# A change to a kernel

A Trainium2 kernel in Tile. Each change is traced through the code before it is run; then its result is given, and at the end why.

## The kernel

This version passes the check below.

~~~python
import math
from contextlib import ExitStack
import numpy as np
import concourse.bass as bass
import concourse.tile as tile
from concourse import mybir
from concourse._compat import with_exitstack
from concourse.bass_types import dram_disjoint_views
from concourse.masks import make_identity, make_upper_triangular
F32 = mybir.dt.float32
I32 = mybir.dt.int32
BF16 = mybir.dt.bfloat16
AF = mybir.ActivationFunctionType
ALU = mybir.AluOpType
AX = mybir.AxisListType
PSUM = bass.MemoryType.PSUM
DRAM = bass.MemoryType.DRAM
P = 128
NHEAD = 16
HD = 32
EPS = 1e-5
CAPACITY_FACTOR = 1.25
G = 8
WAIT, PE, DVE = "wait", "pe", "dve"
def at_once(steps):
    while True:
        try:
            next(steps)
        except StopIteration as end:
            return end.value
class Block:
    def __init__(self, nc, tc, T, D, E, F):
        self.nc, self.tc = nc, tc
        self.T, self.D, self.E, self.F = T, D, E, F
        self.NT, self.KD, self.KF = T // P, D // P, F // P
        self.C = int(math.ceil(CAPACITY_FACTOR * T / E))
        self.NB = -(-self.C // P)
        self.last = self.C - (self.NB - 1) * P
        assert E * self.NB <= P and self.last * 2 == P and D % 2 == 0
        self.NS = self.NB * E * P
        self.copy = nc.scalar.copy
    def constants(self, pool, w_router):
        nc = self.nc
        self.ident = pool.tile([P, P], F32, name="ident")
        make_identity(nc, self.ident)
        self.before = pool.tile([P, P], F32, name="before")
        make_upper_triangular(nc, self.before, val=1.0, diag=False)
        self.ones = pool.tile([P, P], F32, name="ones")
        nc.vector.memset(self.ones, 1.0)
        self.rev = pool.tile([P, G, self.E], F32, name="rev")
        nc.gpsimd.iota(
            self.rev, pattern=[[0, G], [-1, self.E]], base=self.E, channel_multiplier=0,
            allow_small_or_imprecise_dtypes=True,
        )
        self.token = pool.tile([P, self.NT], F32, name="token")
        nc.gpsimd.iota(
            self.token, pattern=[[P, self.NT]], base=0, channel_multiplier=1,
            allow_small_or_imprecise_dtypes=True,
        )
        self.w_router = pool.tile([P, self.KD, self.E], F32, name="w_router")
        nc.sync.dma_start(self.w_router, w_router.rearrange("(k p) e -> p k e", p=P))
        self.fold = pool.tile([P, self.E], F32, name="fold")
        nc.vector.tensor_copy(self.fold, self.ident[:, 0 : self.E])
        for k in range(1, P // self.E):
            nc.vector.tensor_tensor(
                self.fold, self.fold, self.ident[:, k * self.E : (k + 1) * self.E], ALU.add
            )
        self.power = pool.tile([P, G], F32, name="power")
        nc.vector.memset(self.power, -0.5)
    def stats(self, pool, mv, x):
        st = pool.tile([P, 6], F32, tag="bnst", bufs=4, name="st")
        self.nc.vector.bn_stats(st, x)
        self.nc.vector.bn_aggr(mv, st)
    def normalizing(self, pool, mv):
        nc, G = self.nc, mv.shape[1]
        r, n, r2, n2 = (
            pool.tile([P, G], F32, tag=name, name=name) for name in ("rstd", "nmr", "r2", "n2")
        )
        nc.vector.tensor_scalar(r, mv[:, :, 1], EPS, None, ALU.add)
        nc.gpsimd.tensor_tensor(r, r, self.power[:, 0:G], ALU.pow)
        yield WAIT, 2
        nc.vector.scalar_tensor_tensor(n, mv[:, :, 0], -1.0, r, ALU.mult, ALU.mult)
        nc.vector.tensor_scalar(r2, r, 0.5, 1.0, ALU.mult, ALU.add)
        nc.vector.tensor_scalar(n2, n, 0.5, None, ALU.mult)
        return r, n, r2, n2
    def normalize(self, h, x, by, j):
        r, n, _, _ = by
        self.nc.scalar.activation(
            h, x, AF.Identity, bias=n[:, j : j + 1], scale=r[:, j : j + 1]
        )
    def normalize_(self, h, x, by, j):
        r, n, _, _ = by
        self.nc.vector.tensor_scalar(
            h, x, r[:, j : j + 1], n[:, j : j + 1], ALU.mult, ALU.add
        )
    def rest(self, out, x, by, j, at=slice(0, P)):
        _, _, r2, n2 = by
        self.nc.vector.tensor_scalar(
            out, x, r2[at, j : j + 1], n2[at, j : j + 1], ALU.mult, ALU.add
        )
    def transposed(self, psum, tag, out, x):
        tp = psum.tile([P, self.KD, P], F32, tag=tag, name="tp")
        for k in range(self.KD):
            self.nc.tensor.transpose(tp[:, k, :], x[:, k * P : (k + 1) * P], self.ident)
        self.copy(out, tp)
    def logits(self, hs, lg, pool, psum, tag, bufs=2):
        nc, E, KD = self.nc, self.E, self.KD
        xT = pool.tile([P, KD, 4 * P], F32, tag="xT", bufs=bufs, name="xT")
        j = 0
        for h in hs:
            if isinstance(h, tuple):
                yield h
                continue
            yield PE, 0.6
            self.transposed(psum, tag, xT[:, :, j * P : (j + 1) * P], h)
            j += 1
        yield WAIT, 1
        yield PE, 1.1
        pl = psum.tile([P, 4 * P], F32, tag=tag, name="pl")
        for k in range(KD):
            nc.tensor.matmul(
                pl[k * E : (k + 1) * E, :], self.w_router[:, k, :], xT[:, k, :],
                start=True, stop=True,
            )
        parts = pool.tile([P, 4 * P], F32, tag="parts", bufs=1, name="parts")
        self.copy(parts, pl)
        yield WAIT, 1
        yield PE, 1.8
        lp = psum.tile([P, 4, E], F32, tag=tag, name="lp")
        for j in range(4):
            nc.tensor.matmul(
                lp[:, j, :], parts[:, j * P : (j + 1) * P], self.fold, start=True, stop=True
            )
        self.copy(lg, lp)
        yield WAIT, 1
    def route(self, t0, lg, pool, psum, tag, carry, table):
        nc, E, C, G = self.nc, self.E, self.C, lg.shape[1]
        rev = self.rev[:, 0:G, :]
        def wide(name):
            return pool.tile([P, G, E], F32, tag=name, bufs=1, name=name)
        def narrow(name, dtype=F32):
            return pool.tile([P, G], dtype, tag=name, bufs=2, name=name)
        def over_e(x):
            return x.unsqueeze(2).to_broadcast([P, G, E])
        token = self.token[:, t0 : t0 + G]
        ex, oh = wide("ex"), wide("oh")
        mx, se, m = narrow("mx"), narrow("se"), narrow("m")
        row = pool.tile([P, G, 2], F32, tag="row", name="row")
        yield DVE, 1.5
        nc.vector.tensor_reduce(mx, lg, AX.X, ALU.max)
        nc.vector.tensor_tensor(ex, lg, over_e(mx), ALU.subtract)
        nc.scalar.activation(ex, ex, AF.Exp)
        nc.vector.tensor_tensor(lg, lg, over_e(mx), ALU.is_equal)
        nc.vector.tensor_tensor(lg, lg, rev, ALU.mult)
        yield DVE, 1.6
        nc.vector.tensor_reduce(m, lg, AX.X, ALU.max)
        nc.vector.tensor_tensor(oh, rev, over_e(m), ALU.is_equal)
        run = pool.tile([P, G + 1, E], F32, tag="run", bufs=2, name="run")
        nc.vector.tensor_copy(run[:, 0, :], carry)
        for j in range(G):
            nc.vector.tensor_tensor(run[:, j + 1, :], run[:, j, :], oh[:, j, :], ALU.add)
        yield WAIT, 1
        yield PE, 1.2
        pp = psum.tile([P, G, E], F32, tag=tag, name="pp")
        nc.tensor.matmul(
            pp.rearrange("p g e -> p (g e)"), self.before,
            oh.rearrange("p g e -> p (g e)"), start=True, stop=False,
        )
        nc.tensor.matmul(
            pp.rearrange("p g e -> p (g e)"), self.ones,
            run[:, 0:G, :].rearrange("p g e -> p (g e)"), start=False, stop=True,
        )
        nc.vector.tensor_tensor(lg, pp, oh, ALU.mult)
        yield DVE, 1.2
        nc.vector.tensor_reduce(se, ex, AX.X, ALU.add)
        nc.vector.reciprocal(se, se)
        nc.vector.tensor_scalar(row[:, :, 1], se, 0.5, None, ALU.mult)
        nc.vector.tensor_copy(row[:, :, 0], token)
        pos, ok, s, u = narrow("pos"), narrow("ok"), narrow("s"), narrow("u")
        slot = narrow("slot", I32)
        nc.vector.tensor_reduce(pos, lg, AX.X, ALU.add)
        yield DVE, 2.0
        nc.vector.scalar_tensor_tensor(s, m, float(-P), pos, ALU.mult, ALU.add)
        for i in range(1, self.NB):
            nc.vector.tensor_scalar(
                u, pos, float(i * P), float((E - 1) * P), ALU.is_ge, ALU.mult
            )
            nc.vector.tensor_tensor(s, s, u, ALU.add)
        nc.vector.tensor_scalar(ok, pos, float(C), None, ALU.is_lt)
        nc.vector.tensor_scalar(s, s, float(E * P - self.NS), None, ALU.add)
        nc.vector.tensor_tensor(s, s, token, ALU.subtract)
        nc.vector.tensor_tensor(s, s, ok, ALU.mult)
        nc.vector.tensor_tensor(s, s, token, ALU.add)
        nc.vector.tensor_scalar(slot, s, float(self.NS), None, ALU.add)
        for j in range(G):
            nc.gpsimd.indirect_dma_start(
                out=table[t0 + j],
                out_offset=bass.IndirectOffsetOnAxis(ap=slot[:, j : j + 1], axis=0),
                in_=row[:, j, :],
                in_offset=None,
            )
        return run[:, G, :]
    def experts(self, table, src, dst, w_gate, w_up, w_down):
        nc, tc, C, KD, KF, D, E, T = self.nc, self.tc, self.C, self.KD, self.KF, self.D, self.E, self.T
        NB, n, half = self.NB, self.last, self.D // 2
        parts = [(i, min(P, C - i)) for i in range(0, C, P)]
        wide = dram_disjoint_views(dst, E * NB)
        with (
            tc.tile_pool(name="et", bufs=1) as tp,
            tc.tile_pool(name="ew", bufs=2) as wp,
            tc.tile_pool(name="ea", bufs=2) as ap,
            tc.tile_pool(name="eps", bufs=2, space=PSUM) as ps,
        ):
            R = NB * E
            rows = tp.tile([R, P, 2], F32, name="slots")
            nc.sync.dma_start(rows, table[0 : self.NS, :].rearrange("(r s) c -> r s c", s=P))
            nc.vector.tensor_copy(rows[R - E : R, n:P, :], rows[R - E : R, 0:n, :])
            at = [tp.tile([P, R], F32, name=f"at{i}") for i in range(2)]
            for i in range(2):
                pt = ps.tile([P, R], F32, tag="tp", name="pt")
                nc.tensor.transpose(pt, rows[:, :, i], self.ident[:R, :R])
                nc.vector.tensor_copy(at[i], pt)
            ids, gates = at
            come, go = tp.tile([P, R], I32, name="come"), tp.tile([P, R], I32, name="go")
            nc.vector.tensor_scalar(come, ids, float(T - 1), None, ALU.min)
            nc.vector.tensor_copy(go[:, 0 : R - E], ids[:, 0 : R - E])
            for i in range(2):
                nc.vector.tensor_scalar(
                    go[i * n : (i + 1) * n, R - E : R], ids[i * n : (i + 1) * n, R - E : R],
                    2.0, float(i), ALU.mult, ALU.add,
                )
            for e in range(E):
                wg = wp.tile([P, KD, self.F], F32, tag="wg", name="wg")
                wu = wp.tile([P, KD, self.F], F32, tag="wu", name="wu")
                wd = wp.tile([P, KF, D], F32, tag="wd", name="wd")
                for t, w in ((wg, w_gate), (wu, w_up), (wd, w_down)):
                    nc.sync.dma_start(t, w[e].rearrange("(k p) f -> p k f", p=P))
                x = ap.tile([P, NB, D], F32, tag="x", name="x")
                mv = ap.tile([P, NB, 2], F32, tag="mv", name="mv")
                for i in range(NB):
                    nc.gpsimd.indirect_dma_start(
                        out=x[:, i, :], out_offset=None, in_=src,
                        in_offset=bass.IndirectOffsetOnAxis(
                            ap=come[:, i * E + e : i * E + e + 1], axis=0
                        ),
                    )
                    self.stats(ap, mv[:, i, :], x[:, i, :])
                by = at_once(self.normalizing(ap, mv))
                b = ap.tile([P, NB, D], F32, tag="b", name="b")
                for i in range(NB):
                    self.normalize(b[:, i, :], x[:, i, :], by, i)
                    if i < NB - 1:
                        self.rest(x[:, i, :], x[:, i, :], by, i)
                rest = ap.tile([P, half], F32, tag="rest", name="rest")
                for i in range(2):
                    p = slice(i * n, (i + 1) * n)
                    self.rest(
                        rest[p, :], x[p, NB - 1, i * half : (i + 1) * half], by, NB - 1, p
                    )
                bT = ap.tile([P, KD, C], F32, tag="bT", name="bT")
                for k in range(KD):
                    tp_ = ps.tile([P, C], F32, tag="tp", name="tp")
                    for i, (a, m) in enumerate(parts):
                        nc.tensor.transpose(
                            tp_[:, a : a + m], b[:m, i, k * P : (k + 1) * P],
                            self.ident[:m, :m],
                        )
                    nc.vector.tensor_copy(bT[:, k, :], tp_)
                a = ap.tile([P, KF, C], F32, tag="a", name="a")
                for f in range(KF):
                    gp = ps.tile([P, C], F32, tag="gp", name="gp")
                    up = ps.tile([P, C], F32, tag="up", name="up")
                    for acc, w in ((gp, wg), (up, wu)):
                        for k in range(KD):
                            nc.tensor.matmul(
                                acc, w[:, k, f * P : (f + 1) * P], bT[:, k, :],
                                start=(k == 0), stop=(k == KD - 1),
                            )
                    sg = ap.tile([P, C], F32, tag="sg", name="sg")
                    nc.scalar.activation(sg, gp, AF.Silu)
                    nc.vector.tensor_tensor(a[:, f, :], sg, up, ALU.mult)
                for i in range(NB):
                    yp = ps.tile([P, D], F32, tag="yp", name="yp")
                    ys = ap.tile([P, D], F32, tag="ys", bufs=3, name="ys")
                    gate = gates[:, i * E + e : i * E + e + 1]
                    index = go[:, i * E + e : i * E + e + 1]
                    to = wide[e * NB + i]
                    if i < NB - 1:
                        for f in range(KF):
                            nc.tensor.matmul(
                                yp, a[:, f, i * P : (i + 1) * P], wd[:, f, :],
                                start=(f == 0), stop=(f == KF - 1),
                            )
                        nc.vector.scalar_tensor_tensor(
                            ys, yp, gate, x[:, i, :], ALU.mult, ALU.add
                        )
                    else:
                        for f in range(KF):
                            for c in range(2):
                                nc.tensor.matmul(
                                    yp[c * n : (c + 1) * n, 0:half], a[:, f, i * P : C],
                                    wd[:, f, c * half : (c + 1) * half],
                                    start=(f == 0), stop=(f == KF - 1),
                                )
                        ys = ys[:, 0:half]
                        nc.vector.scalar_tensor_tensor(
                            ys, yp[:, 0:half], gate, rest, ALU.mult, ALU.add
                        )
                        to = to.rearrange("t (c d) -> (t c) d", c=2)
                    nc.gpsimd.indirect_dma_start(
                        out=to, out_offset=bass.IndirectOffsetOnAxis(ap=index, axis=0),
                        in_=ys, in_offset=None, bounds_check=to.shape[0] - 1, oob_is_err=False,
                    )
class Attention:
    SLOTS = 16
    def __init__(self, s, L, B, x1, x2, out, table, inverse, zero, weights, biases, cos, sin):
        self.s, self.nc, self.tc = s, s.nc, s.tc
        self.L, self.B, self.LT, self.KD = L, B, L // P, s.KD
        self.x1, self.x2, self.out, self.table, self.carry = x1, x2, out, table, zero
        self.inverse = inverse
        self.done = set()
        self.there = set()
        self.routed = 0
        self.weights, self.biases, self.cos, self.sin = weights, biases, cos, sin
        self.tasks, self.behind, self.half, self.now = [], [], None, 0
        self.credit = 0.0
        self.hT, self.w_qk, self.qk, self.v, self.oT = ({} for _ in range(5))
        self.mrow, self.over, self.mv, self.held = ({} for _ in range(4))
    def start(self, task, rank=2):
        entry = [task, None, 0, rank]
        self.queue(entry)
        self.advance(entry)
    def queue(self, entry):
        self.tasks.insert(sum(other[3] <= entry[3] for other in self.tasks), entry)
    def product(self):
        if entry := self.ready(PE):
            self.tasks.remove(entry)
            self.queue(entry)
            self.advance(entry)
    def advance(self, entry):
        try:
            kind, n = next(entry[0])
        except StopIteration:
            self.tasks.remove(entry)
            return
        entry[1:3] = (kind, self.now + n) if kind == WAIT else (kind, n)
    def ready(self, kind):
        for entry in self.tasks:
            if entry[1] == kind and (kind != WAIT or entry[2] <= self.now):
                return entry
        return None
    def step(self, share, most=2.4):
        self.credit = min(self.credit + share, max(share, most))
        for entry in list(self.tasks):
            while entry in self.tasks:
                if entry[1] == WAIT and entry[2] <= self.now:
                    self.advance(entry)
                elif entry[1] == DVE and self.credit >= entry[2]:
                    self.credit -= entry[2]
                    self.advance(entry)
                else:
                    break
    def finish(self):
        while self.tasks:
            self.now += 1
            self.step(100)
            while self.ready(PE):
                self.product()
    def group(self):
        try:
            next(self.half)
        except StopIteration:
            self.half = None
    def stage(self, top, sum_, fill, begin, whole=False):
        for i in range(self.SLOTS):
            self.now += 1
            prs = {}
            first, second = self.phases(top, sum_)
            self.phase(i, *first, prs)
            for rank, task in begin.get(i, ()):
                self.start(task, rank)
            self.step(1.3 if top else 4)
            if self.half:
                assert i not in fill
                self.group()
            elif i in fill:
                self.half = fill[i]()
                self.group()
                if whole:
                    self.group()
            if second:
                self.phase(i, *second, prs)
            self.last_sums()
            if sum_:
                self.behind.append((*sum_, i, prs))
            if not self.half:
                self.product()
            self.step(0.9)
    def phases(self, top, sum_):
        if top and sum_:
            x = self.now % 2
            return (
                ((top, [(0, 1 - x)]), (sum_, [(2, x)])),
                ((top, [(2, 2)]), (sum_, [(0, x)])),
            )
        both = [(pair, (2 * self.now + i) % 3) for i, pair in enumerate((0, 2))]
        return ((top, both) if top else (), (sum_, both) if sum_ else ()), None
    def last_sums(self):
        for args in self.behind:
            self.weighed(*args)
        self.behind = []
    def run(self):
        nc, tc = self.nc, self.tc
        F, KD = mybir.EngineType, self.KD
        with (
            tc.tile_pool(name="bw", bufs=1) as wp,
            tc.tile_pool(name="b", bufs=2) as pool,
            tc.tile_pool(name="bps", bufs=1, space=PSUM) as psum,
        ):
            self.pool, self.psum = pool, psum
            self.constants(wp)
            with tc.manual_schedule(engines={F.PE, F.Activation, F.DVE, F.Pool}):
                self.s.copy = nc.vector.tensor_copy
                self.load(2)
                for half in range(2):
                    self.start(self.prepare(0, half, 0))
                    self.finish()
                self.load_qk(0, 0)
                for f in self.project(0, 0):
                    at_once(f())
                    self.now += 1
                    self.step(100)
                self.finish()
                units = [(b, c) for b in range(self.B) for c in range(KD)]
                for i, (b, c) in enumerate(units):
                    self.stage(
                        (b, c), units[i - 1] if i else None, self.fill(b, c), self.begin(b, c),
                        whole=(i == 0),
                    )
                b = self.B - 1
                self.stage(
                    None, units[-1], dict(zip((9, 10, 11, 12), self.output(b, 0))),
                    {14: [(2, self.finished(b, 0))]}, whole=True,
                )
                self.last_sums()
                for f in self.output(b, 1):
                    at_once(f())
                    self.now += 1
                    self.step(100)
                self.start(self.finished(b, 1))
                self.finish()
                self.s.copy = nc.scalar.copy
    def begin(self, b, c):
        tasks = {}
        if c == 1:
            if b > 0:
                tasks[2] = [(0, self.loaded(3))]
            if b + 1 < self.B:
                tasks[3] = [(1, self.prepare(b + 1, 0, 3))]
        if c == 2:
            if b + 1 < self.B:
                tasks[2] = [(1, self.prepare(b + 1, 1, 4))]
            if b > 0:
                tasks[3] = [(2, self.finished(b - 1, 0))]
        if c == 3:
            if 0 < b < self.B - 1:
                tasks[2] = [(0, self.loaded(2))]
            if b > 0:
                tasks[3] = [(2, self.finished(b - 1, 1))]
        return tasks
    def fill(self, b, c):
        qk = self.project(*self.following(b, c))
        if b == c == 0:
            self.v_groups = self.values(0)
            v, self.v_groups = self.v_groups[:7], self.v_groups[7:]
            return dict(enumerate(qk + v))
        if c == 0:
            v, self.v_groups = self.v_groups[:4], self.v_groups[4:]
            return dict(zip((0, 2, 4, 6, 8, 10, 12, 14), qk + v))
        first, others = [], []
        if c == 1:
            first = self.v_groups
            self.o_groups = [f for half in range(2) for f in self.output(b - 1, half)] if b else []
        elif self.o_groups:
            first, self.o_groups = self.o_groups[:1], self.o_groups[1:]
        if c == 3:
            if b + 1 < self.B:
                self.v_groups = self.values(b + 1)
                others, self.v_groups = self.v_groups[:3], self.v_groups[3:]
        else:
            others, self.o_groups = self.o_groups[:3], self.o_groups[3:]
        return (
            dict(zip((0,), first)) | dict(zip((2, 4, 8, 12), qk)) | dict(zip((6, 10, 14), others))
        )
    def following(self, b, c):
        return (b, c + 1) if c + 1 < self.KD else (b + 1, 0)
    def constants(self, wp):
        nc, s, KD, L = self.nc, self.s, self.KD, self.L
        D = s.D
        bq, bk, bv, bo = self.biases
        self.cs = wp.tile([P, L], F32, name="cs")
        self.sn = wp.tile([P, L], F32, name="sn")
        nc.sync.dma_start(self.cs, self.cos)
        nc.sync.dma_start(self.sn, self.sin)
        self.bias = wp.tile([P, 3, KD], F32, name="bias")
        for i, a in enumerate((bq, bk, bv)):
            nc.sync.dma_start(self.bias[:, i, :], a)
        self.scale = 1.0 / math.sqrt(HD)
        nc.vector.tensor_scalar(
            self.bias[:, 0, :], self.bias[:, 0, :], self.scale, None, ALU.mult
        )
        self.ident16 = wp.tile([P, P], BF16, name="ident16")
        nc.vector.tensor_copy(self.ident16, s.ident)
        self.ones16 = wp.tile([P, P], BF16, name="ones16")
        nc.vector.memset(self.ones16, 1.0)
        self.pieces = [wp.tile([P, 4, 4, HD], BF16, name=f"pieces{i}") for i in range(2)]
        for t in self.pieces:
            nc.vector.memset(t, 0.0)
        self.junk = wp.tile([P, 512], F32, name="junk")
        bo_ = self.pool.tile([P, D], F32, tag="oT", bufs=9, name="bo")
        nc.sync.dma_start(bo_, bo.partition_broadcast(P))
        self.load(3)
        pb = self.psum.tile([P, D], F32, tag="m", name="pb")
        for k in range(KD):
            wide = self.pool.tile([P, P], F32, tag="wide", name="wide")
            nc.vector.tensor_copy(wide, self.bias[:, 2, k : k + 1].to_broadcast([P, P]))
            nc.tensor.matmul(
                pb, wide, self.w_vo[:, k, :], start=(k == 0), stop=(k == KD - 1)
            )
        nc.vector.tensor_tensor(bo_, bo_, pb, ALU.add)
        self.bo16 = wp.tile([P, D], BF16, name="bo16")
        nc.vector.memset(self.bo16, 0.0)
        piece = self.pool.tile([P, D], BF16, tag="piece", bufs=1, name="piece")
        for i in range(3):
            nc.vector.tensor_copy(piece, bo_)
            p = slice(i * 32, i * 32 + 1)
            nc.vector.tensor_copy(self.bo16[p, :], piece[p, :])
            nc.vector.tensor_tensor(bo_, bo_, piece, ALU.subtract)
    def load(self, which):
        self.w_vo = self.pool.tile([P, self.KD, self.s.D], F32, tag="wvo", bufs=1, name="wvo")
        self.nc.sync.dma_start(
            self.w_vo, self.weights[which].rearrange("(k p) e -> p k e", p=P)
        )
    def loaded(self, which):
        self.load(which)
        yield from ()
    def prepare(self, b, half, later):
        nc, s, pool, D = self.nc, self.s, self.pool, self.s.D
        while half and (b, 0) not in self.there:
            yield WAIT, 1
        xs = []
        for j in range(4):
            t = b * self.LT + half * 4 + j
            x = pool.tile([P, D], F32, tag="xt", bufs=4, name="xt")
            nc.sync.dma_start(x, self.x1[t * P : (t + 1) * P, :])
            xs.append(x)
        yield WAIT, 1
        since = self.now
        mv = pool.tile([P, 4, 2], F32, tag="mv", name="mv")
        for j, x in enumerate(xs):
            yield DVE, 0.9
            s.stats(pool, mv[:, j, :], x)
        yield DVE, 0.2
        by = yield from s.normalizing(pool, mv)
        yield WAIT, max(1, later + since - self.now)
        self.hT[b, half] = hT = pool.tile([P, self.KD, 4 * P], F32, tag="hT", bufs=3, name="hT")
        for j, x in enumerate(xs):
            yield DVE, 0.5
            s.normalize_(x, x, by, j)
            yield PE, 0.6
            s.transposed(self.psum, "m", hT[:, :, j * P : (j + 1) * P], x)
        self.there.add((b, half))
    def load_qk(self, b, c):
        w = self.pool.tile([P, 2, self.KD, P], F32, tag="wqk", name="wqk")
        for which in range(2):
            self.nc.sync.dma_start(
                w[:, which, :, :],
                self.weights[which][:, c * P : (c + 1) * P].rearrange("(k p) e -> p k e", p=P),
            )
        self.w_qk[b, c] = w
    def project(self, b, c):
        nc, pool, KD = self.nc, self.pool, self.KD
        if b == self.B:
            return []
        self.load_qk(*self.following(b, c))
        w = self.w_qk[b, c]
        self.qk[b, c] = dst = {}
        work = []
        for which, n in ((0, 0), (1, 0), (1, 1), (0, 1)):
            def group(n=n, which=which):
                assert (b, n) in self.there, (b, c, n)
                if n == 0:
                    name = "qk"[which]
                    dst[which] = pool.tile([P, self.L], F32, tag=name, bufs=3, name=name)
                acc = self.psum.tile([P, 512], F32, tag="m", name="pq")
                for k in range(KD):
                    if k == KD // 2:
                        yield
                    nc.tensor.matmul(
                        acc, w[:, which, k, :], self.hT[b, n][:, k, :],
                        start=(k == 0), stop=(k == KD - 1),
                    )
                self.start(self.rotated(dst[which], b, c, which, n, acc), rank=0)
            work.append(group)
        return work
    def rotated(self, dst, b, c, which, n, acc):
        nc, pool = self.nc, self.pool
        cols = slice(n * 512, (n + 1) * 512)
        raw = pool.tile([P, 512], F32, tag="raw", name="raw")
        rot = pool.tile([P, 512], F32, tag="rot", name="rot")
        nc.vector.tensor_scalar(
            raw, acc, self.scale if which == 0 else 1.0, self.bias[:, which, c : c + 1],
            ALU.mult, ALU.add,
        )
        half = HD // 2
        for h in range(P // HD):
            a, m, z = h * HD, h * HD + half, (h + 1) * HD
            nc.sync.dma_start(rot[a:m, :], raw[m:z, :])
            nc.sync.dma_start(rot[m:z, :], raw[a:m, :])
        yield WAIT, 1
        nc.gpsimd.tensor_tensor(raw, raw, self.cs[:, cols], ALU.mult)
        yield WAIT, 1
        yield DVE, 1.3
        nc.vector.tensor_tensor(rot, rot, self.sn[:, cols], ALU.mult)
        nc.vector.tensor_tensor(dst[:, cols], raw, rot, ALU.add)
        self.done.add((b, c, which, n))
    def values(self, b):
        nc, KD, D, LT = self.nc, self.KD, self.s.D, self.LT
        self.v[b] = {}
        work = []
        for t in range(LT):
            def group(t=t):
                v = self.pool.tile([P, D], F32, tag="v", bufs=12, name="v")
                acc = self.psum.tile([P, D], F32, tag="m", name="pv")
                hT, at = self.hT[b, t // 4], t % 4 * P
                for k in range(KD):
                    if k == KD // 2:
                        yield
                    nc.tensor.matmul(
                        acc, hT[:, k, at : at + P], self.w_vo[:, k, :],
                        start=(k == 0), stop=(k == KD - 1),
                    )
                nc.vector.tensor_copy(v, acc)
                self.v[b][t] = v
            work.append(group)
        return work
    def phase(self, i, tops, sums, prs):
        nc, pool, psum = self.nc, self.pool, self.psum
        heads = [slice(h * HD, (h + 1) * HD) for h in range(4)]
        def tile(name, place):
            return psum.tile([P, 2, 512], F32, tag=f"s{place}", name=name)
        if sums:
            unit, sums = sums
            q, k = self.qk[unit][0], self.qk[unit][1]
            n, t = divmod(i, self.LT)
            row = self.mrow[(*unit, n)]
            sums = [(pair, tile("sb", place)) for pair, place in sums]
            for pair, sb in sums:
                for h in range(2):
                    at = (pair + h) * HD
                    nc.tensor.matmul(
                        sb[:, h, :], self.ones16[at : at + 3, :], row[at : at + 3, :],
                        start=True, stop=False,
                    )
        if tops:
            top, tops = tops
            qa, ka = self.qk[top][0], self.qk[top][1]
            g, rest = divmod(i, 8)
            m, j = divmod(rest, 4)
            assert {(*top, 0, g), (*top, 1, m)} <= self.done, (top, i, self.done, self.tasks)
            if rest == tops[0][0] == 0:
                self.held = {
                    name: pool.tile([P, 2, 4, 4], F32, tag=name, name=name)
                    for name in ("nm", "total")
                }
            nm, se = (self.held[name] for name in ("nm", "total"))
            tops = [(pair, tile("sa", place)) for pair, place in tops]
            for pair, sa in tops:
                for h in range(2):
                    at = heads[pair + h]
                    nc.tensor.matmul(
                        sa[:, h, :], qa[at, (g * 4 + j) * P : (g * 4 + j + 1) * P],
                        ka[at, m * 512 : (m + 1) * 512], start=True, stop=True,
                    )
        for pair, sb in sums:
            for h in range(2):
                at = heads[pair + h]
                nc.tensor.matmul(
                    sb[:, h, :], k[at, t * P : (t + 1) * P], q[at, n * 512 : (n + 1) * 512],
                    start=False, stop=True,
                )
            prs[pair] = pr = pool.tile([P, 2, 512], F32, tag="pr", bufs=4, name="pr")
            nc.scalar.activation(pr, sb, AF.Exp)
        for pair, sa in tops:
            nc.vector.tensor_reduce(
                nm[:, m, j, pair : pair + 2], sa, AX.X, ALU.max, negate=True
            )
            for h in range(pair, pair + 2):
                nc.scalar.activation(
                    self.junk, sa[:, h - pair, :], AF.Exp, bias=nm[:, m, j, h : h + 1],
                    accum_out=se[:, m, j, h : h + 1],
                )
            if rest == 7 and pair == 2:
                self.start(self.rows_of(*top, g, nm, se), rank=0)
    def rows_of(self, b, c, g, nm, se):
        nc, pool = self.nc, self.pool
        yield WAIT, 1
        yield DVE, 0.4
        m = pool.tile([P, 4, 4], F32, tag="top", name="top")
        away = pool.tile([P, 2, 4, 4], F32, tag="away", name="away")
        nc.vector.tensor_tensor(m, nm[:, 0, :, :], nm[:, 1, :, :], ALU.min)
        for n in range(2):
            nc.vector.tensor_tensor(away[:, n, :, :], m, nm[:, n, :, :], ALU.subtract)
        nc.scalar.activation(away, away, AF.Exp)
        yield WAIT, 1
        yield DVE, 1.6
        nc.vector.tensor_tensor(se, se, away, ALU.mult)
        over = pool.tile([P, 4, 4], F32, tag="sum", name="sum")
        nc.vector.tensor_tensor(over, se[:, 0, :, :], se[:, 1, :, :], ALU.add)
        nc.vector.reciprocal(over, over)
        p = self.pieces[g]
        for i in range(3):
            nc.vector.tensor_copy(p[:, :, :, i], m)
            if i < 2:
                nc.vector.tensor_tensor(m, m, p[:, :, :, i], ALU.subtract)
        yield WAIT, 1
        yield PE, 0.7
        bank = self.psum.tile([P, 512], F32, tag="m", name="tp16")
        tp = bank[:, 0:256].bitcast(BF16).rearrange("p (t q) -> p t q", t=4)
        for t in range(4):
            nc.tensor.transpose(
                tp[:, t, :], p[:, t, :, :].rearrange("p h d -> p (h d)"), self.ident16
            )
        nc.tensor.transpose(
            bank[0:16, 256:384], over.rearrange("p t h -> p (t h)"), self.s.ident
        )
        self.mrow[b, c, g] = row = pool.tile([P, 512], BF16, tag="mrow", bufs=4, name="mrow")
        nc.vector.tensor_copy(row, tp.rearrange("p t q -> p (t q)"))
        few = pool.tile([16, P], F32, tag="few", name="few")
        nc.vector.tensor_copy(few, bank[0:16, 256:384])
        kept = self.inverse[g]
        nc.sync.dma_start(kept.rearrange("h (t q) -> t h q", q=P), few)
        self.over[b, c, g] = d = pool.tile([P, 512], F32, tag="d", bufs=3, name="d")
        for h in range(4):
            nc.sync.dma_start(
                d[h * HD : (h + 1) * HD, :], kept[h : h + 1, :].partition_broadcast(HD)
            )
    def weighed(self, b, c, i, prs):
        nc, LT = self.nc, self.LT
        n, t = divmod(i, LT)
        if t == 0:
            self.po = self.psum.tile([P, 512], F32, tag="po", name="po")
        for h in range(4):
            at = h * HD
            nc.tensor.matmul(
                self.po[at : at + HD, :], self.v[b][t][:, c * P + at : c * P + at + HD],
                prs[h // 2 * 2][:, h % 2, :], start=(t == 0), stop=(t == LT - 1),
            )
        if t == LT - 1:
            self.oT[b, c, n] = oT = self.pool.tile([P, 512], F32, tag="oT", bufs=9, name="oT")
            nc.vector.tensor_tensor(oT, self.po, self.over[b, c, n], ALU.mult)
    def output(self, b, half):
        nc, pool, KD, D = self.nc, self.pool, self.KD, self.s.D
        work = []
        for j in range(4):
            def group(j=j):
                if j == 0:
                    self.mv[b, half] = pool.tile([P, 4, 2], F32, tag="mv3", name="mv3")
                t = b * self.LT + half * 4 + j
                x = pool.tile([P, D], F32, tag="xr", name="xr")
                nc.sync.dma_start(x, self.x1[t * P : (t + 1) * P, :])
                acc = self.psum.tile([P, D], F32, tag="m", name="px")
                nc.tensor.matmul(acc, self.ones16, self.bo16, start=True, stop=False)
                for c in range(KD):
                    if c == KD // 2:
                        yield
                    nc.tensor.matmul(
                        acc, self.oT[b, c, half][:, j * P : (j + 1) * P], self.w_vo[:, c, :],
                        start=False, stop=(c == KD - 1),
                    )
                nc.vector.tensor_tensor(x, x, acc, ALU.add)
                nc.sync.dma_start(self.x2[t * P : (t + 1) * P, :], x)
                self.start(self.measured(self.mv[b, half][:, j, :], x), rank=1)
            work.append(group)
        return work
    def measured(self, mv, x):
        yield DVE, 0.9
        self.s.stats(self.pool, mv, x)
    def finished(self, b, half):
        nc, s, pool, D = self.nc, self.s, self.pool, self.s.D
        while self.routed < b * 2 + half:
            yield WAIT, 1
        yield DVE, 0.2
        by = yield from s.normalizing(pool, self.mv[b, half])
        first = b * self.LT + half * 4
        def fetch(j):
            x = pool.tile([P, D], F32, tag="h3", bufs=3, name="h3")
            nc.sync.dma_start(x, self.x2[(first + j) * P : (first + j + 1) * P, :])
            return x
        xs = [fetch(0)]
        yield WAIT, 2
        def rows():
            for j in range(4):
                if j < 3:
                    xs.append(fetch(j + 1))
                yield from left(j)
                yield xs[j]
        def left(j):
            yield DVE, 1.0
            rest = pool.tile([P, D], F32, tag="rs", name="rs")
            s.rest(rest, xs[j], by, j)
            nc.sync.dma_start(self.out[(first + j) * P : (first + j + 1) * P, :], rest)
            s.normalize_(xs[j], xs[j], by, j)
        lg = pool.tile([P, 4, s.E], F32, tag="lg", name="lg")
        yield from s.logits(rows(), lg, pool, self.psum, "m", bufs=1)
        self.carry = yield from s.route(
            first, lg, pool, self.psum, "m", self.carry, self.table
        )
        self.routed += 1
@with_exitstack
def tile_macaron(
    ctx: ExitStack, tc: tile.TileContext, x, wqT, wkT, wvT, woT, bq, bk, bv, bo,
    w_router, w_gate, w_up, w_down, cos, sin, out,
):
    nc = tc.nc
    B, L, D = x.shape
    E, _, F = w_gate.shape
    T = B * L
    s = Block(nc, tc, T, D, E, F)
    NT, NG = s.NT, s.NT // G
    dram = ctx.enter_context(tc.tile_pool(name="dram", bufs=1, space=DRAM))
    x1 = dram.tile([T, D], F32, name="x1")
    x2 = dram.tile([T, D], F32, name="x2")
    tables = [dram.tile([s.NS + T, 2], F32, name=f"table{i}") for i in range(2)]
    inverse = [dram.tile([P // HD, 512], F32, name=f"inverse{i}") for i in range(2)]
    const = ctx.enter_context(tc.tile_pool(name="const", bufs=1))
    s.constants(const, w_router)
    zero = const.tile([P, E], F32, name="zero")
    nc.vector.memset(zero, 0.0)
    xf = x.rearrange("b l d -> (b l) d")
    of = out.rearrange("b l d -> (b l) d")
    with (
        tc.tile_pool(name="a", bufs=3) as pool,
        tc.tile_pool(name="aps", bufs=6, space=PSUM) as psum,
    ):
        none = pool.tile([P, s.NS // P, 2], F32, tag="none", bufs=1, name="none")
        nc.vector.memset(none[:, :, 0], float(T))
        nc.vector.memset(none[:, :, 1], 0.0)
        for table in tables:
            nc.scalar.dma_start(
                table[0 : s.NS, :].rearrange("(p r) c -> p r c", p=P), none
            )
        views = dram_disjoint_views(tables[0], NT)
        carry = zero
        for g in range(NG):
            rows = slice(g * G * P, (g + 1) * G * P)
            xg = pool.tile([P, G, D], F32, tag="xg", name="xg")
            hg = pool.tile([P, G, D], F32, tag="hg", name="hg")
            mv = pool.tile([P, G, 2], F32, tag="mv", name="mv")
            nc.sync.dma_start(xg, xf[rows, :].rearrange("(j p) d -> p j d", p=P))
            for j in range(G):
                s.stats(pool, mv[:, j, :], xg[:, j, :])
            by = at_once(s.normalizing(pool, mv))
            for j in range(G):
                s.normalize(hg[:, j, :], xg[:, j, :], by, j)
                s.rest(xg[:, j, :], xg[:, j, :], by, j)
            nc.sync.dma_start(x1[rows, :].rearrange("(j p) d -> p j d", p=P), xg)
            lg = pool.tile([P, G, E], F32, tag="lg", name="lg")
            for j in range(0, G, 4):
                at_once(s.logits(
                    [hg[:, j + i, :] for i in range(4)], lg[:, j : j + 4, :], pool, psum, "ps"
                ))
            carry = at_once(s.route(g * G, lg, pool, psum, "ps", carry, views))
    s.experts(tables[0], xf, x1, w_gate, w_up, w_down)
    Attention(
        s, L, B, x1, x2, of, dram_disjoint_views(tables[1], NT), inverse, zero,
        (wqT, wkT, wvT, woT), (bq, bk, bv, bo), cos, sin,
    ).run()
    s.experts(tables[1], x2, of, w_gate, w_up, w_down)
def rope(L):
    f = np.float32
    inv = f(1.0) / np.power(f(10000.0), np.arange(0, HD, 2, dtype=f) / f(HD))
    freqs = inv[:, None] * np.arange(L, dtype=f)[None, :]
    c, s = np.cos(freqs).astype(f), np.sin(freqs).astype(f)
    return np.tile(np.concatenate([c, c]), (P // HD, 1)), np.tile(
        np.concatenate([-s, s]), (P // HD, 1)
    )
def kernel(**inputs):
    import concourse.bacc as bacc
    from concourse.bass_utils import run_bass_kernel_spmd
    i = {k: np.asarray(v) for k, v in inputs.items()}
    x = i["L0_attn_x"]
    cos, sin = rope(x.shape[1])
    given = {"x": x}
    given |= {f"w{n}T": i[f"L0_attn_W{n}"].T for n in "qkvo"}
    given |= {f"b{n}": i[f"L0_attn_b{n}"].reshape(-1, P).T for n in "qkv"}
    given |= {"bo": i["L0_attn_bo"]}
    given |= {n: i[f"L0_ffn_{n}"] for n in ("w_router", "w_gate", "w_up", "w_down")}
    given |= {"cos": cos, "sin": sin}
    nc = bacc.Bacc("TRN2", target_bir_lowering=False, num_devices=1)
    arrays, args = {}, {}
    for name, a in given.items():
        a = np.ascontiguousarray(a)
        arrays[f"in_{name}"] = a
        args[name] = nc.dram_tensor(
            f"in_{name}", a.shape, mybir.dt.from_np(a.dtype), kind="ExternalInput"
        ).ap()
    out = nc.dram_tensor("out", x.shape, F32, kind="ExternalOutput").ap()
    with tile.TileContext(nc) as tc:
        tile_macaron(tc, **args, out=out)
    r = run_bass_kernel_spmd(nc, [arrays], core_ids=[0])
    return r.results[0]["out"]
~~~

## The check

Each version is built for the chip and then run in the instruction-level simulator with its race detector on. The run must end, and the outputs must be finite and agree with the reference within bounds. A version can fail by a data race, a semaphore race, a deadlock, NaN or inf, wrong values, a read of memory that it has not written, or a refusal by the build. The simulator fills memory that was never written with NaN and refuses most reads of bytes that still belong to an earlier tile. Tile gives a tile its slot at its first write; tiles of one tag take their slots in the order in which the code first writes them, while other ready work may be reordered; a deadlock over slots is found when the kernel is built. The race detector takes semaphore waits and drains, with what follows from them, as order. Queue order serves between TensorE's matmuls and transposes, except in the row-tile case below; on another engine it does not order a compute instruction's write after an earlier compute instruction's read, whatever the distance. It also counts as data races, when nothing orders them, two engines on one PSUM bank and 32-partition quadrant, reads included; two matmuls from different row tiles of one tiling mode into one bank and quadrant; and two Pool instructions in which different Q7 cores both read or both write the same 16 partitions, the cores being counted from each operand's start partition. A wait on an engine's compute instruction covers its earlier compute instructions. Most reads of SBUF or PSUM bytes last written under another tensor's name are refused, padding included.

## Change 1, to the kernel above

~~~diff
--- before.py
+++ after.py
@@ -200,7 +200,14 @@
                 in_offset=None,
             )
         return run[:, G, :]
-    def experts(self, table, src, dst, w_gate, w_up, w_down):
+    def lengths(self, pool, psum, counts):
+        nc, E = self.nc, self.E
+        pc = psum.tile([P, E], F32, tag="tp", name="pc")
+        nc.tensor.matmul(pc, self.ones, counts, start=True, stop=True)
+        arm = pool.tile([P, E], I32, name="arm")
+        nc.vector.tensor_scalar(arm, pc, float(self.C - self.last), None, ALU.is_gt)
+        return arm
+    def experts(self, table, counts, src, dst, w_gate, w_up, w_down):
         nc, tc, C, KD, KF, D, E, T = self.nc, self.tc, self.C, self.KD, self.KF, self.D, self.E, self.T
         NB, n, half = self.NB, self.last, self.D // 2
         parts = [(i, min(P, C - i)) for i in range(0, C, P)]
@@ -229,7 +236,9 @@
                     go[i * n : (i + 1) * n, R - E : R], ids[i * n : (i + 1) * n, R - E : R],
                     2.0, float(i), ALU.mult, ALU.add,
                 )
+            arm = self.lengths(tp, ps, counts)
             for e in range(E):
+                which = nc.tensor.value_load(arm[0:1, e : e + 1], min_val=0, max_val=1)
                 wg = wp.tile([P, KD, self.F], F32, tag="wg", name="wg")
                 wu = wp.tile([P, KD, self.F], F32, tag="wu", name="wu")
                 wd = wp.tile([P, KF, D], F32, tag="wd", name="wd")
@@ -270,12 +279,14 @@
                 for f in range(KF):
                     gp = ps.tile([P, C], F32, tag="gp", name="gp")
                     up = ps.tile([P, C], F32, tag="up", name="up")
-                    for acc, w in ((gp, wg), (up, wu)):
-                        for k in range(KD):
-                            nc.tensor.matmul(
-                                acc, w[:, k, f * P : (f + 1) * P], bT[:, k, :],
-                                start=(k == 0), stop=(k == KD - 1),
-                            )
+                    for branch in tc.Switch({mybir.EngineType.PE: which}, 2):
+                        N = (C - n, C)[branch]
+                        for acc, w in ((gp, wg), (up, wu)):
+                            for k in range(KD):
+                                nc.tensor.matmul(
+                                    acc[:, 0:N], w[:, k, f * P : (f + 1) * P], bT[:, k, 0:N],
+                                    start=(k == 0), stop=(k == KD - 1),
+                                )
                     sg = ap.tile([P, C], F32, tag="sg", name="sg")
                     nc.scalar.activation(sg, gp, AF.Silu)
                     nc.vector.tensor_tensor(a[:, f, :], sg, up, ALU.mult)
@@ -298,7 +309,8 @@
                         for f in range(KF):
                             for c in range(2):
                                 nc.tensor.matmul(
-                                    yp[c * n : (c + 1) * n, 0:half], a[:, f, i * P : C],
+                                    yp[c * n : (c + 1) * n, 0:half],
+                                    a[:, f, i * P : C],
                                     wd[:, f, c * half : (c + 1) * half],
                                     start=(f == 0), stop=(f == KF - 1),
                                 )
@@ -313,11 +325,12 @@
                     )
 class Attention:
     SLOTS = 16
-    def __init__(self, s, L, B, x1, x2, out, table, inverse, zero, weights, biases, cos, sin):
+    def __init__(self, s, L, B, x1, x2, out, table, inverse, zero, counts, weights, biases, cos,
+                 sin):
         self.s, self.nc, self.tc = s, s.nc, s.tc
         self.L, self.B, self.LT, self.KD = L, B, L // P, s.KD
         self.x1, self.x2, self.out, self.table, self.carry = x1, x2, out, table, zero
-        self.inverse = inverse
+        self.inverse, self.counts = inverse, counts
         self.done = set()
         self.there = set()
         self.routed = 0
@@ -449,6 +462,7 @@
                     self.step(100)
                 self.start(self.finished(b, 1))
                 self.finish()
+                nc.vector.tensor_copy(self.counts, self.carry)
                 self.s.copy = nc.scalar.copy
     def begin(self, b, c):
         tasks = {}
@@ -837,6 +851,7 @@
     s.constants(const, w_router)
     zero = const.tile([P, E], F32, name="zero")
     nc.vector.memset(zero, 0.0)
+    counts = const.tile([P, E], F32, name="counts")
     xf = x.rearrange("b l d -> (b l) d")
     of = out.rearrange("b l d -> (b l) d")
     with (
@@ -871,12 +886,13 @@
                     [hg[:, j + i, :] for i in range(4)], lg[:, j : j + 4, :], pool, psum, "ps"
                 ))
             carry = at_once(s.route(g * G, lg, pool, psum, "ps", carry, views))
-    s.experts(tables[0], xf, x1, w_gate, w_up, w_down)
+        nc.vector.tensor_copy(counts, carry)
+    s.experts(tables[0], counts, xf, x1, w_gate, w_up, w_down)
     Attention(
-        s, L, B, x1, x2, of, dram_disjoint_views(tables[1], NT), inverse, zero,
+        s, L, B, x1, x2, of, dram_disjoint_views(tables[1], NT), inverse, zero, counts,
         (wqT, wkT, wvT, woT), (bq, bk, bv, bo), cos, sin,
     ).run()
-    s.experts(tables[1], x2, of, w_gate, w_up, w_down)
+    s.experts(tables[1], counts, x2, of, w_gate, w_up, w_down)
 def rope(L):
     f = np.float32
     inv = f(1.0) / np.power(f(10000.0), np.arange(0, HD, 2, dtype=f) / f(HD))
~~~

### Trace

1. The hunks in the diff's order.
   - `lengths`: a new PSUM tile `pc` [128, E] on tag "tp", one fp32 matmul of `self.ones` by `counts`, and a new I32 tile `arm` written by VectorE.
   - `experts` signature: takes `counts`.
   - Before and in the expert loop: `arm` is built once, and TensorE loads `arm[0:1, e]` into a register per expert.
   - Gate/up matmuls: they move into a two-way `tc.Switch` on PE and write `acc[:, 0:N]`, with N = `(C - n, C)[branch]`.
   - Down matmul: a line break only.
   - `Attention`: stores `counts`, and copies `self.carry` into it at the end of `run`.
   - `tile_macaron`: new const tile `counts`, a copy from `carry` inside the first pool's block, and the new arguments.

2. Sizes. `pl[k * E : (k + 1) * E, :]` is a matmul output that starts at partition k·E. The Trainium skill's TensorE page allows starts at 0/32/64/96. `parts` copies all 128 partitions of `pl`, so KD·E = 128 fits these lines, which with D = 512 (one bank for `yp`) gives KD = 4 and E = 32. L is 1024, as 16 slots split by `divmod(i, self.LT)` into two halves. C is ceil(1.25·B·1024/32) = 40·B. The assertion wants a remainder of 64 in the last block and 32·NB ≤ 128. B = 8 gives C = 320, NB = 3, n = 64, T = 8192. So C - n = 256.

3. Is `counts` right? `run[:, 0, :]` is the carry, and each `run[:, j + 1, :]` adds `oh[:, j, :]`. After the last group, `carry` on partition p holds the number of that partition's tokens sent to each expert. The all-ones matmul sums the partitions, so every row of `pc` holds the full count per expert, in exact small integers. The first copy stands inside the `with` of pool "a", so `carry` is alive. The second stands after `self.finish()`, when `finished(7, 1)` has set the last carry. Both writers use the name `counts` before its reads. Closed.

4. Are the new operands legal? `pc` is 32 fp32 columns, 128 bytes, in one bank. VectorE reads that PSUM tile and writes I32 to SBUF, which is allowed. `arm[0:1, e : e + 1]` is an SBUF element, and the register takes 0 or 1, within `min_val` and `max_val`. Tag "tp" has two slots and `pt` used both; `pc` reuses the first after its copy into `at[0]`, so no cycle arises. Banks: tp, gp, up, yp at two each make 8, unchanged. `arm` and `counts` add 128 bytes of content each per partition; growth is small.

5. Does the second write of `counts` collide with the first `experts` call? The PE matmul of the first call reads it, and the DVE copy comes much later in `run`. Tile tracks the write after the read, and the const tile is one tracked object. Closed.

6. Are the two branches sound as accumulation groups? Each trip writes `gp` with k = 0 as start and k = 3 as stop, then `up` likewise in another bank. Start covers the same columns 0:N as the later three. In branch 1, N = 320 covers the whole tile. In branch 0, N = 256, and every matmul writes columns 0 to 255 only. The groups inside that range are correct.

7. Who writes columns 256 to 319 of `gp` and `up` in branch 0? After the switch the code runs `nc.scalar.activation(sg, gp, AF.Silu)`, whose input is the whole [128, 320], and `nc.vector.tensor_tensor(a[:, f, :], sg, up, ALU.mult)`, which reads the whole of `up`. Nothing outside the switch writes these tiles: no memset and no other matmul. For f = 0, a new `gp` takes a slot whose last 64 columns hold nothing written for this tile. For f = 1 the other slot is the same, and f = 2 comes back to the first slot as a new tile. The 64 columns are either never written, or left by an earlier `gp`, an earlier pool's tile, or an earlier expert. `first_mm` does not help either: the skill's PSUM page says it clears bits over the bank and leaves unwritten bytes with their old data.

8. Could branch 0 never be taken? Each token with a unique first maximum gives one one-hot entry: `m` is the largest `rev` among the maxima, so `oh` has exactly one 1. The counts therefore sum to 8192 over 32 experts, a mean of exactly 256. `arm` is 1 only for a count above 256, and all 32 counts above 256 would sum to at least 8224. So at least one expert has arm 0 in every call, whatever the data; with spread counts, about half would.

9. Is the garbage harmless in the result? With count ≤ 256 every slot of the last block is empty, its ids are T = 8192, and `go` is 16384 or 16385. The scatter's bound is `to.shape[0] - 1` = 16383, so these rows are dropped. In the down matmul, `a[:, f, 256:320]` is the stationary operand and its columns map to output rows c·64 to c·64+63 of `yp` alone, so valid blocks are not touched. The output would be right on silicon with finite leftovers. That closes wrong values, but not the read itself, since the check refuses bytes of an earlier tile at the ScalarE read, before any dropping.

10. Races from the switch? Only PE branches; ScalarE and VectorE wait for the tiles after it. Both arms contain the same number of matmuls on the same two banks. No second engine enters the banks inside. The printed lines show no unordered pair.

11. Weighing. The read of `gp[:, 256:320]` by the Silu activation is certain for the first expert with at most 256 tokens, in the first `experts` call, and is met before anything else. If the bank part was never written, it would hold NaN, but that is still the same unwritten read. The forecast is a refusal of the read of unwritten or stale PSUM bytes.

Verdict before the run: it reads memory that it has not written, or goes out of bounds (chance of passing: 4 in 100).

### Result

The version read memory that it had not written, or went out of bounds.

~~~text
RuntimeError: Attempt to read data for psum tensor gp_1840 (id: 112) accessed memory that's potentially conflicting with
  - tp_1632 (line 102, id: 100)
~~~

## Trying a fix

Step 7 found this fault. The read tensor `gp_1840` is the tile whose columns 256 to 319 branch 0 leaves unwritten; `tp_1632`, line 102, is the earlier tile of `transposed` still holding bytes there. `up` has the same gap, so both tails get a write outside the switch.

~~~diff
--- before.py
+++ after.py
@@ -280,4 +280,6 @@
                     gp = ps.tile([P, C], F32, tag="gp", name="gp")
                     up = ps.tile([P, C], F32, tag="up", name="up")
+                    for acc in (gp, up):
+                        nc.vector.memset(acc[:, C - n : C], 0.0)
                     for branch in tc.Switch({mybir.EngineType.PE: which}, 2):
                         N = (C - n, C)[branch]
~~~

Both tails now belong to `gp` and `up` in either branch: branch 0 leaves zeros, and branch 1 overwrites them through its start matmul. No tile or bank is added. The new risk is VectorE and TensorE in one bank; Tile should order the memset before the matmuls, even those on columns 0 to 255. A fault in the switch or the second `experts` call could still be hidden, but nothing printed points to one. Chance of passing: 85 in 100.

The patched version passed the check.

The run confirms that writing both tails outside the switch satisfies the check; it was not run on a chip. The patch cures the fault for the check and keeps the narrowed matmuls. The matmuls on each tile now wait for a VectorE `memset`, in branch 1 too, where they overwrite its zeros. The code shows no other tile with this gap. The `up` hunk was not tested alone.

## Why change 1 failed

The rule is the check's: it refuses most reads of bytes that still belong to an earlier tile, this one included. Before the change each k = 0 matmul wrote all C columns of `acc`, so the full-width reads were covered. The unwritten columns reach only the last block's rows, which the short branch drops by the scatter bound. The code thus suggests that a chip's output would be unharmed; not run.

On a chip. Only the checker objects to this; by the code and the pages no harm to the result on a chip follows (not run).

The trace in hindsight. The forecast was right. Step 7 decided it, with step 8 showing that the short branch must be taken whenever counts sum to T over E experts with mean `C - n`. The shapes E = 32, B = 8, C = 320 were derived from the code's lines and its assertion, not printed; the argument does not need the exact values beyond C - n being the mean. Step 7 left the owner of the bytes open; the message names a "tp" tile. Step 10's statements that both arms contain the same number of matmuls on the same two banks, and that no second engine enters those banks inside, hold by the code. The first result did not test its conclusion about order; the patched version, with its `memset` before the switch, passed with the race detector on.

To carry over. When a runtime branch narrows what is written to a tile, check that, whichever branch is taken, every later read of that tile finds all the bytes it takes written under the tile's own name, inside the branch or outside it before the read.
